# A change to a kernel

A Trainium2 kernel in raw Bass. Each change is traced through the code before it is run; then its result is given, and at the end why.

## The inputs

From the reference program:

~~~python
kernel_name = 'mk_adaln_ffn_d2_seqx_r4_35e4f6'
~~~

The reference program's inputs, by name, type and shape:

~~~text
x: float32 [8, 256, 1024]
itok_B_1_14: int32 [8]
itok_B_1_7: int32 [8]
L0_cond_weight: float32 [16, 1024, 1024]
L0_ffn_gamma: float32 [1024]
L0_ffn_beta: float32 [1024]
L0_ffn_w1: float32 [1024, 1024]
L0_ffn_b1: float32 [1024]
L0_ffn_w3: float32 [1024, 1024]
L0_ffn_b3: float32 [1024]
L1_cond_weight: float32 [1024, 1024]
L1_cond_bias: float32 [1024]
L1_cond_lora_a_weights: float32 [8, 16, 1024]
L1_cond_lora_b_weights: float32 [8, 1024, 16]
L1_cond_scaling_factors: float32 [8]
L1_ffn_W_res: float32 [16, 1024]
L1_ffn_W_pre: float32 [4, 1024]
L1_ffn_W_post: float32 [4, 1024]
L1_ffn_H_res_base: float32 [4, 4]
L1_ffn_H_pre_base: float32 [4]
L1_ffn_H_post_base: float32 [4]
L1_ffn_gate: float32 [1]
L1_ffn_W_branch: float32 [256, 256]
~~~

## The kernel

This version passes the check below. Parts that the changes do not touch are left out, as marked.

~~~python
from contextlib import ExitStack
import concourse.bass as bass
from concourse import mybir
F32 = mybir.dt.float32
F32R = mybir.dt.float32r
BF16 = mybir.dt.bfloat16
I32 = mybir.dt.int32
ALU = mybir.AluOpType
ACT = mybir.ActivationFunctionType
AX = mybir.AxisListType
P = 128
LN_EPS = 1e-5
RMS_EPS = 1.1920929e-07
QMAX = 127.0
Q_FLOOR = 1e-8
ROUND = 1.5 * 2.0 ** 23
INV_TAU = 10.0
SINKHORN = 50
def adaln_ffn(nc, x_tok, x_tr, cond_w, ids_cond, ids_lora, gamma, beta, w1, b1, w3, b3, base_w, base_w_nat,
              lora_a, lora_bt, lora_b_nat, bias_row, bias_col, scaling, head_w, head_base, gate, branch_w, out):
    NB, _, NTOK, D = x_tok.shape
    KC = D // P
    PAIRS = KC // 2
    S = NTOK * P
    NT = NB * NTOK
    H2 = D // 2
    NA, RANK = lora_bt.shape[0], lora_bt.shape[1]
    NS = 4
    C = D // NS
    NH = head_w.shape[2]
    NR = NS * NS
    LO, LZ = 2 * 32, 3 * 32
    VC = 32
    GROUP = NT // 2
    HG = GROUP // 2
    MIX = 4
    x1_dram = nc.dram_tensor("x1_scratch", (NT, P, D), F32).ap()
    r_dram = nc.dram_tensor("r_scratch", (NT, P, D), F32).ap()
    y_dram = nc.dram_tensor("y_scratch", (NT, P, D), F32).ap()
    sw_dram = nc.dram_tensor("wscale_scratch", (2, KC, P), F32).ap()
    c_dram = nc.dram_tensor("lorahead_scratch", (NA, RANK, NH), F32).ap()
    cb_dram = nc.dram_tensor("biashead_scratch", (1, NH), F32).ap()
    def wait(eng, sem, n):
        if isinstance(n, int) and n <= 0:
            return
        eng.wait_ge(sem, n)
    with ExitStack() as ctx:
        def sb_in(c, name, shape, dt):
            return c.enter_context(nc.sbuf_tensor(name, shape, dt))
        def sb(name, shape, dt):
            return sb_in(ctx, name, shape, dt)
        def sem(name):
            return ctx.enter_context(nc.semaphore(name))
        PS = ctx.enter_context(nc.psum_tensor("PS", [P, 8, H2], F32))
        T_BANK, O_BANK, LL_BANK, LG_BANK = 4, 6, 6, 7
        w_hi = [sb(f"w_hi{i}", [P, 2, D], F32R) for i in range(PAIRS)]
        w_lo = [sb(f"w_lo{i}", [P, 2, D], F32R) for i in range(PAIRS)]
        w_raw = [sb(f"w_raw{i}", [P, 2, D], F32) for i in range(2)]
        ident = sb("ident", [P, P], F32)
        av_hi = sb("av_hi", [P, KC, P], F32R)
# ... lines 61 to 67 left out
        def sa(name, shape, dt):
            return sb_in(part_a, name, shape, dt)
        x_raw = [sa(f"x_raw{i}", [P, 2, S], F32) for i in range(2)]
        x_hi = [sa(f"x_hi{i}", [P, 2, S], F32R) for i in range(PAIRS)]
        x_lo = [sa(f"x_lo{i}", [P, 2, S], F32R) for i in range(PAIRS)]
        w1q = sa("w1q", [P, KC, D], BF16)
        w3q = sa("w3q", [P, KC, D], BF16)
# ... lines 75 to 88 left out
        ST = len(stage)
# ... lines 90 to 123 left out
        hz = sb("hz", [P, NTOK, NH], F32)
        my = [w_raw[i // 2][:, i % 2, :] for i in range(MIX)]
        mr = [sb(f"mr{i}", [P, D], F32) for i in range(MIX)]
        md = [sb(f"md{i}", [P, D], F32) for i in range(2)]
# ... lines 128 to 136 left out
        wld = [sem(f"wld{i}") for i in range(2)]
        whi_done, wlo_done, l0_pair, l0_evac = sem("whi_done"), sem("wlo_done"), sem("l0_pair"), sem("l0_evac")
        ln_step, ln_sqrt, q1_done, q2_done = sem("ln_step"), sem("ln_sqrt"), sem("q1_done"), sem("q2_done")
        t1_done, e1_done, m1_done, o1_done = sem("t1_done"), sem("e1_done"), sem("m1_done"), sem("o1_done")
# ... lines 141 to 162 left out
        B_LOADS = 7
        NW = 2 * KC
        NST = 3 * KC
        LN_OPS = 13
        G_OPS = 3
        HD_OPS = 14
        K_OPS = 6
        SK_OPS = 12
        B_ITERS = 12
        @block.sync
        def _(sp):
            sp.dma_start(ids[0:1, 0, :], ids_cond).then_inc(ids_ld, 16)
            sp.dma_start(ids[0:1, 1, :], ids_lora).then_inc(ids_ld, 16)
            sp.wait_ge(ids_ld, 32)
            def load_w(s, pr, dyn=True):
                n = s * PAIRS + pr
                if dyn:
                    a = sp.value_load(ids[0:1, 0, bass.ds(s, 1)], min_val=0, max_val=cond_w.shape[0] - 1)
                wait(sp, wlo_done, n - 1)
                if dyn:
                    src = cond_w[bass.ds(a, 1), :, 2 * pr:2 * pr + 2, :].rearrange("a p c n -> (a p) c n")
                    sp.dma_start(w_raw[pr % 2][:, :, :], src).then_inc(wld[pr % 2], 16)
                    xs = x_tr[bass.ds(s, 1), :, 2 * pr:2 * pr + 2, :].rearrange("a p c n -> (a p) c n")
                    sp.dma_start(x_raw[pr % 2][:, :, :], xs).then_inc(wld[pr % 2], 16)
                else:
                    sp.dma_start(w_raw[pr % 2][:, :, :], base_w[:, 2 * pr:2 * pr + 2, :]).then_inc(wld[pr % 2], 16)
            def load_stage(m):
                if m >= ST and m - ST < NW:
                    sp.wait_ge(st_T, 2 * (m - ST + 1))
                elif m >= ST:
                    sp.wait_ge(v_mm, m - ST + 1 - NW)
                src = (w1, w3, base_w_nat)[m // KC]
                sp.dma_start(stage[m % ST], src[m % KC]).then_inc(st_ld[m % ST], 16)
            def load_xres(s):
                wait(sp, x1_done, NTOK * s)
                sp.dma_start(xres[:, :, :], x_tok[bass.ds(s, 1), :, :, :].rearrange("a p t n -> (a p) t n")).then_inc(xr_ld, 16)
            def store_x1(s, t):
                sp.wait_ge(x1_done, NTOK * s + t + 1)
                sp.dma_start(x1_dram[bass.ds(NTOK * s + t, 1), :, :].rearrange("a p n -> (a p) n"),
                             x1buf[t][:, :]).then_inc(x1_st[t], 16)
            for n in range(2 * PAIRS):
                load_w(n // PAIRS, n % PAIRS)
                load_stage(2 * n)
                load_stage(2 * n + 1)
            for m in range(4 * PAIRS, NST):
                load_stage(m)
            sp.wait_ge(st_inv, NW)
            with nc.allow_non_contiguous_dma(reason="2048 scales, once"):
                sp.dma_start(sw_dram.rearrange("w c p -> p (w c)"), wsc[:, 1, :]).then_inc(swst, 16)
            sp.wait_ge(swst, 16)
# ... lines 213 to 222 left out
            sp.wait_ge(c_st, 32)
            def step_a(s, stream=True, store=True):
                if stream:
                    load_w(s + 1, 0)
                    load_w(s + 1, 1)
                if store:
                    store_x1(s - 2, 0)
                if stream:
                    load_w(s + 1, 2)
                if store:
                    store_x1(s - 2, 1)
                if stream:
                    load_w(s + 1, 3)
                if store:
                    load_xres(s - 1)
            load_w(2, 2)
            load_w(2, 3)
            with sp.Fori(2, NB - 1) as s:
                step_a(s)
            for pr in range(PAIRS):
                load_w(NB, pr, dyn=False)
            step_a(NB - 1, stream=False)
            step_a(NB, stream=False)
            store_x1(NB - 1, 0)
            store_x1(NB - 1, 1)
            def load_x1n(b, t):
                sp.wait_ge(x1_st[t], 16 * NB)
                wait(sp, xt_done, 4 * (b - 1) + 2 * t + 2)
                sp.dma_start(x1n[t][:, :], x1_dram[bass.ds(NTOK * b + t, 1), :, :].rearrange("a p n -> (a p) n")
                             ).then_inc(x1n_ld[t], 16)
            def load_lora(b):
                a = sp.value_load(ids[0:1, 1, bass.ds(b, 1)], min_val=0, max_val=NA - 1)
                wait(sp, a_lo, b)
                sp.dma_start(a_st[:, :, :], lora_a[bass.ds(a, 1), :, :, :].rearrange("a p c r -> (a p) c r")).then_inc(a_ld, 16)
                wait(sp, e_lo, b)
                for r in (0, 32, 64):
                    sp.dma_start(estage[r:r + RANK, 0:D], lora_bt[bass.ds(a, 1), :, :].rearrange("a r n -> (a r) n")).then_inc(e_ld, 16)
                    sp.dma_start(estage[r:r + RANK, D:D + NH], c_dram[bass.ds(a, 1), :, :].rearrange("a r n -> (a r) n")).then_inc(e_ld, 16)
                    sp.dma_start(e_scale[r:r + RANK, :], scaling[bass.ds(a, 1), :].to_broadcast([RANK, 1])).then_inc(e_ld, 16)
            def load_xr(b):
                for t in range(NTOK):
                    wait(sp, r_st[t], 16 * b)
                    sp.dma_start(xr[t][:, :], x1_dram[bass.ds(NTOK * b + t, 1), :, :].rearrange("a p n -> (a p) n")
                                 ).then_inc(xrb_ld, 16)
            def store_y(b):
                for t in range(NTOK):
                    sp.wait_ge(xp_step, 8 * b + 7 + t)
                    sp.dma_start(y_dram[bass.ds(NTOK * b + t, 1), :, :].rearrange("a p n -> (a p) n"), y[t][:, :]
                                 ).then_inc(y_st[t], 16)
            def store_r(b):
                for t in range(NTOK):
                    sp.wait_ge(rr_done, NTOK * b + t + 1)
                    sp.dma_start(r_dram[bass.ds(NTOK * b + t, 1), :, :].rearrange("a p n -> (a p) n"), xr[t][:, :]
                                 ).then_inc(r_st[t], 16)
            def step_b(b, first=False, last=False):
                if not first:
                    store_y(b - 1)
                if not last:
                    for t in range(NTOK):
                        load_x1n(b + 1, t)
                    load_lora(b + 1)
                if not first:
                    store_r(b - 1)
                load_xr(b)
            for t in range(NTOK):
                load_x1n(0, t)
            sp.wait_ge(b_set, 1)
            for r in (RANK, 32 + RANK, 64 + RANK):
                sp.dma_start(estage[r:r + 1, 0:D], bias_row).then_inc(b_ld, 16)
                sp.dma_start(estage[r:r + 1, D:D + NH], cb_dram).then_inc(b_ld, 16)
            sp.dma_start(wbst[:, :, :], branch_w).then_inc(b_ld, 16)
            load_lora(0)
            step_b(0, first=True)
            with sp.Fori(1, NB - 1) as b:
                step_b(b)
            step_b(NB - 1, last=True)
            def load_mix(j, i):
                sp.dma_start(my[i], y_dram[bass.ds(j, 1), :, :].rearrange("a p n -> (a p) n")).then_inc(my_ld[i], 16)
                sp.dma_start(mr[i][:, :], r_dram[bass.ds(j, 1), :, :].rearrange("a p n -> (a p) n")).then_inc(my_ld[i], 16)
            for t in range(NTOK):
                sp.wait_ge(y_st[t], 16 * (NB - 1))
                sp.wait_ge(r_st[t], 16 * (NB - 1))
            sp.wait_ge(wlo_done, PAIRS * (NB + 1))
            for i in range(MIX - 1):
                load_mix(i, i)
            store_y(NB - 1)
            store_r(NB - 1)
            for t in range(NTOK):
                sp.wait_ge(y_st[t], 16 * NB)
                sp.wait_ge(r_st[t], 16 * NB)
            def store_mix(j, i):
                sp.wait_ge(mx_step, j + 1)
                sp.dma_start(out[bass.ds(j, 1), :, :].rearrange("a p n -> (a p) n"), mr[i][:, :]).then_inc(o_st[i], 16)
            def turns(jp, first=False, last=False):
                for i in range(MIX):
                    store_mix(jp * MIX + i, i)
                    if last and i >= 1:
                        continue
                    if not (first and i == 0):
                        sp.wait_ge(o_st[i - 1], 16 * jp if i == 0 else (jp + 1) * 16)
                    load_mix(jp * MIX + (i + MIX - 1), (i - 1) % MIX)
            turns(0, first=True)
            with sp.Fori(1, NT // MIX - 1) as jp:
                turns(jp)
            turns(NT // MIX - 1, last=True)
            for i in range(MIX):
                sp.wait_ge(o_st[i], NT // MIX * 16)
        @block.gpsimd
        def _(pool):
            nc.gpsimd.memset(ident[:, :], 0.0).then_inc(id_zero, 1)
            pool.wait_ge(id_zero, 1)
            nc.gpsimd.affine_select(out=ident[:, :], in_=ident[:, :], compare_op=ALU.not_equal, fill=1.0,
                                    base=0, pattern=[[-1, P]], channel_multiplier=1).then_inc(id_set, 1)
            def split_lo(s, pr, x=True):
                n = s * PAIRS + pr
                pool.wait_ge(whi_done, n + 1)
                if x:
                    nc.gpsimd.tensor_tensor(x_lo[pr][:, :, :], x_raw[pr % 2][:, :, :], x_hi[pr][:, :, :], ALU.subtract)
                nc.gpsimd.tensor_tensor(w_lo[pr][:, :, :], w_raw[pr % 2][:, :, :], w_hi[pr][:, :, :],
                                        ALU.subtract).then_inc(wlo_done, 1)
            def add_b3(s):
                pool.wait_ge(xr_ld, 16 * (s + 1))
                for t in range(NTOK):
                    nc.gpsimd.tensor_tensor(xres[:, t, :], xres[:, t, :], vecs[:, V_B3, :], ALU.add).then_inc(xb3_done, 1)
            def stream(s, x=True, b3=True):
                split_lo(s, 0, x)
                split_lo(s, 1, x)
                if b3:
                    add_b3(s - 2)
                split_lo(s, 2, x)
                split_lo(s, 3, x)
            stream(0, b3=False)
            stream(1, b3=False)
            pool.wait_ge(vec_ld, 16 * 4)
            with pool.Fori(2, NB) as s:
                stream(s)
            stream(NB, x=False)
            add_b3(NB - 1)
            def lora_lo(b):
                pool.wait_ge(a_hi, b + 1)
                nc.gpsimd.tensor_tensor(av_lo[:, :, 0:RANK], a_st[:, :, :], av_hi[:, :, 0:RANK],
                                        ALU.subtract).then_inc(a_lo, 1)
            with pool.Fori(0, NB) as b:
                lora_lo(b)
            def mix_add(j, i):
                for r in range(NS):
                    pool.wait_ge(mp_done, j * NS + (r + 1))
                    if r:
                        pool.wait_ge(ma_done, j * (NS - 1) + r)
                    nc.gpsimd.tensor_tensor(mr[i][:, :], mr[i][:, :], md[r % 2][:, :],
                                            ALU.add).then_inc(ma_done if r < NS - 1 else mx_step, 1)
            def mix_add_last(jj, i):
                pool.wait_ge(mp_done, jj + (NS * GROUP + 1))
                nc.gpsimd.tensor_tensor(mr[i][:, :], mr[i][:, :], md[i % 2][:, :], ALU.add).then_inc(ma_done, 1)
            with pool.Fori(0, GROUP // MIX) as jp:
                for i in range(MIX):
                    mix_add(jp * MIX + i, i)
            with pool.Fori(0, GROUP // MIX) as jp:
                for i in range(MIX):
                    mix_add_last(jp * MIX + i, i)
        @block.scalar
        def _(act):
            def split_hi(s, pr, x=True, later=0):
                n = s * PAIRS + pr
                act.wait_ge(wld[pr % 2], 32 * (2 * s + pr // 2 + 1) - 16 * later)
                wait(act, l0_pair, n - PAIRS + 1)
                if x:
                    nc.scalar.activation(x_hi[pr][:, :, :], x_raw[pr % 2][:, :, :], ACT.Copy)
                nc.scalar.activation(w_hi[pr][:, :, :], w_raw[pr % 2][:, :, :], ACT.Copy).then_inc(whi_done, 1)
            def evac_stage(m):
                wq = (w1q, w3q)[m // KC]
                for h in range(2):
                    act.wait_ge(st_T, 2 * m + h + 1)
                    nc.scalar.activation(wq[:, 4 * h:4 * h + 4, (m % KC) * P:(m % KC + 1) * P],
                                         PS[:, T_BANK + h, :].rearrange("p (c n) -> p c n", c=4),
                                         ACT.Identity, bias=round_c[:, 1:2]).then_inc(st_ev, 1)
            act.wait_ge(ones_set, 1)
            for pr in range(PAIRS):
                split_hi(0, pr)
                if pr < 2:
                    evac_stage(2 * pr)
                    evac_stage(2 * pr + 1)
                if pr == 2:
                    for v, src in ((V_GAMMA, gamma), (V_BETA, beta), (V_B1, b1), (V_B3, b3)):
                        act.dma_start(vecs[:, v, :], src.to_broadcast([P, D])).then_inc(vec_ld, 16)
                    act.dma_start(w24[:, :, :], head_w).then_inc(misc_ld, 16)
                    act.dma_start(bcol[:, :], bias_col).then_inc(misc_ld, 16)
                    act.dma_start(hbase[:, :], head_base.to_broadcast([P, NH])).then_inc(misc_ld, 16)
                    act.dma_start(gate_c[:, 0:1], gate.to_broadcast([P, 1])).then_inc(misc_ld, 16)
                    act.dma_start(bnat[:, :], lora_b_nat).then_inc(misc_ld, 16)
            for pr in range(2):
                evac_stage(2 * pr + 4)
                evac_stage(2 * pr + 5)
                split_hi(1, pr)
            def evac_l0(s, t):
                act.wait_ge(l0_pair, PAIRS * (s + 1))
                wait(act, t1_done, 4 * (s - 1) + 2 * t + 2)
                nc.scalar.activation(hbuf[t][:, :].rearrange("p (b n) -> p b n", b=2), PS[:, 2 * t:2 * t + 2, :],
                                     ACT.Copy).then_inc(l0_evac, 1)
            def ln_root(s, t):
                j = NTOK * s + t
                act.wait_ge(ln_step, LN_OPS * j + 4)
                nc.scalar.activation(lnst[:, t, 3:4], lnst[:, t, 2:3], ACT.Sqrt).then_inc(ln_sqrt, 1)
            def quant1(s, t):
                act.wait_ge(ln_step, LN_OPS * (NTOK * s + t + 1))
                nc.scalar.activation(hbuf[t][:, :], hbuf[t][:, :], ACT.Identity, bias=round_c[:, 0:1],
                                     scale=lnst[:, t, 9:10]).then_inc(q1_done, 1)
            def gelu(s, t):
                act.wait_ge(g_pre, NTOK * s + t + 1)
                nc.scalar.activation(gbuf[t][:, :], gbuf[t][:, :], ACT.Gelu).then_inc(g_act, 1)
            def quant2(s, t):
                act.wait_ge(g_step, G_OPS * (NTOK * s + t + 1))
                nc.scalar.activation(gbuf[t][:, :], gbuf[t][:, :], ACT.Identity, bias=round_c[:, 0:1],
                                     scale=q2st[:, t, 2:3]).then_inc(q2_done, 1)
# ... lines 437 to 449 left out
            for m in range(KC, NW):
                evac_stage(m)
                if m in (KC + 1, KC + 3):
                    split_hi(1, PAIRS - 2 + m // (KC + 2))
            act.wait_ge(v_mm, KC)
            act.wait_ge(c_mm, 2)
# ... lines 456 to 460 left out
            nc.scalar.activation(av_hi[:, :, VC:VC + NH], PS[:, 5, 0:KC * NH].rearrange("p (c n) -> p c n", c=KC), ACT.Copy).then_inc(v_hi, 1)
            def step_a(s, l0=True, w1_=True, w3_=True, stream=True):
                if w1_:
                    ln_root(s - 1, 0)
                if w3_:
                    evac_T(s - 2, 0, 3)
                if stream:
                    split_hi(s + 1, 0)
                if w1_:
                    quant1(s - 1, 0)
                    ln_root(s - 1, 1)
                if w3_:
                    evac_T(s - 2, 1, 3)
                if stream:
                    split_hi(s + 1, 1)
                if w1_:
                    quant1(s - 1, 1)
                    evac_T(s - 1, 0, 1)
                if stream:
                    split_hi(s + 1, 2)
                if w1_:
                    evac_T(s - 1, 1, 1)
                    gelu(s - 1, 0)
                if stream:
                    split_hi(s + 1, 3)
                if w1_:
                    quant2(s - 1, 0)
                if l0:
                    evac_l0(s, 0)
                    evac_l0(s, 1)
                if w1_:
                    gelu(s - 1, 1)
                    quant2(s - 1, 1)
            step_a(1, w3_=False)
            with act.Fori(2, NB - 1) as s:
                step_a(s)
            step_a(NB - 1, stream=False)
            for pr in range(PAIRS):
                split_hi(NB, pr, x=False, later=pr // 2 + 1)
            step_a(NB, l0=False, stream=False)
            step_a(NB + 1, l0=False, w1_=False, stream=False)
            def evac_xT(b, t):
                for h in range(2):
                    act.wait_ge(xt_done, 4 * b + 2 * t + h + 1)
                    wait(act, l1_done, 4 * (b - 1) + 2 * t + 2)
                    nc.scalar.activation(xT_hi[:, 4 * h:4 * h + 4, t * P:(t + 1) * P],
                                         PS[:, T_BANK + h, :].rearrange("p (c n) -> p c n", c=4), ACT.Copy).then_inc(xh_done, 1)
            def lora_hi(b):
                act.wait_ge(a_ld, 16 * (b + 1))
                wait(act, ll_done, b)
                nc.scalar.activation(av_hi[:, :, 0:RANK], a_st[:, :, :], ACT.Copy).then_inc(a_hi, 1)
            def stack_hi(b):
                act.wait_ge(e_ld, 16 * 9 * (b + 1))
                wait(act, l1_done, 4 * b)
                wait(act, lg_done, b)
                nc.scalar.activation(es[0:LZ, :], estage[:, :], ACT.Copy, scale=e_scale[:, 0:1]).then_inc(e_hi, 1)
            def evac_ll(b):
                act.wait_ge(ll_done, b + 1)
                nc.scalar.activation(fbuf[:, :], PS[:, LL_BANK, 0:S], ACT.Copy)
                nc.scalar.activation(ls[0:RANK, :], PS[0:RANK, LL_BANK, 0:S], ACT.Copy)
                nc.scalar.activation(ls[32:32 + RANK, :], PS[0:RANK, LL_BANK, 0:S], ACT.Copy).then_inc(f_done, 1)
            def evac_y(b, t):
                for h in range(2):
                    act.wait_ge(l1_done, 4 * b + 2 * t + h + 1)
                    wait(act, y_st[t], 16 * b)
                    nc.scalar.activation(y[t][:, h * H2:(h + 1) * H2], PS[:, 2 * t + h, :], ACT.Copy).then_inc(y_ev, 1)
            def square(b, t):
                act.wait_ge(y_ev, 4 * b + 2 * t + 2)
                nc.scalar.activation(sq[:, :], y[t][:, :], ACT.Square, accum_out=hd[:, 0, t:t + 1]).then_inc(ss_done, 1)
            def head_root(b):
                act.wait_ge(hd_step, HD_OPS * b + 1)
                nc.scalar.activation(hd[:, 2, :], hd[:, 1, :], ACT.Sqrt).then_inc(hd_sqrt, 1)
            def head_exp(b):
                act.wait_ge(hd_step, HD_OPS * b + 11)
                nc.scalar.activation(hp[:, :, :, :], sm[:, :, :, :], ACT.Exp).then_inc(hd_exp, 1)
            def evac_xp(b):
                act.wait_ge(xpT_done, b + 1)
                wait(act, br_done, b)
                nc.scalar.activation(xpT_hi[:, :, :, :], PS[:, LG_BANK, :].rearrange("p (t c n) -> p t c n", t=NTOK, c=2),
                                     ACT.Copy).then_inc(xph_done, 1)
            for t in range(NTOK):
                evac_xT(0, t)
            def step_b(b, first=False, last=False):
                stack_hi(b)
                evac_ll(b)
# ... lines 546 to 563 left out
            def exponentials(g):
                act.wait_ge(sk_step, SK_OPS * g + 2)
                nc.scalar.activation(hres[g][:, :, :, :], skz[:, :, :, :], ACT.Exp, scale=INV_TAU).then_inc(sk_exp, 1)
                act.wait_ge(sk_step, SK_OPS * g + 3)
                nc.scalar.activation(ska[:, 1], ska[:, 0], ACT.Ln).then_inc(sk_exp, 1)
                act.wait_ge(sk_step, SK_OPS * g + 6)
                nc.scalar.activation(hres[g][:, :, :, :], hres[g][:, :, :, :], ACT.Exp).then_inc(sk_exp, 1)
            step_b(0, first=True)
            with act.Fori(1, NB // 2) as b:
                step_b(b)
            exponentials(0)
            with act.Fori(NB // 2, NB - 1) as b:
                step_b(b)
            step_b(NB - 1, last=True)
            evac_xp(NB - 1)
            def products(g, j, i, r, slot):
                for q in range(NS):
                    ins = nc.scalar.activation(md[slot][:, q * C:(q + 1) * C], my[i][:, r * C:(r + 1) * C], ACT.Copy,
                                               scale=hflat[g][:, bass.ds(j * NR + q * NS + r, 1)])
                ins.then_inc(mp_done, 1)
            def mix_mul(jp, i, first=False):
                act.wait_ge(my_ld[i], jp * 32 + 32)
                for r in range(NS):
                    if r >= 2:
                        act.wait_ge(ma_done, (jp * MIX + i) * (NS - 1) + (r - 1))
                    elif not (first and i == 0):
                        act.wait_ge(ma_done if r == 0 else mx_step,
                                    (jp * MIX + i) * (NS - 1) if r == 0 else jp * MIX + i)
                    products(0, jp * MIX + i, i, r, r % 2)
            def mix_mul_last(jp, i, first=False):
                act.wait_ge(my_ld[i], jp * 32 + 32 * (GROUP // MIX + 1))
                if not (first and i < 2):
                    act.wait_ge(ma_done, jp * MIX + ((NS - 1) * GROUP + i - 1))
                products(1, jp * MIX + i, i, NS - 1, i % 2)
            act.wait_ge(sk_step, SK_OPS)
            exponentials(1)
            for i in range(MIX):
                mix_mul(0, i, first=True)
            with act.Fori(1, GROUP // MIX) as jp:
                for i in range(MIX):
                    mix_mul(jp, i)
            act.wait_ge(mx_step, GROUP)
            act.wait_ge(sk_step, SK_OPS * 2)
            for i in range(MIX):
                mix_mul_last(0, i, first=True)
            with act.Fori(1, GROUP // MIX) as jp:
                for i in range(MIX):
                    mix_mul_last(jp, i)
        @block.tensor
        def _(pe):
            pe.wait_ge(id_set, 1)
            def l0(s, pr):
                pe.wait_ge(wlo_done, s * PAIRS + pr + 1)
                if pr == 0:
                    wait(pe, l0_evac, NTOK * s)
                for c in range(2):
                    for t in range(NTOK):
                        for xs, ws in ((x_hi, w_hi), (x_hi, w_lo), (x_lo, w_hi)):
                            for h in range(2):
                                mm = pe.matmul(PS[:, 2 * t + h, :], xs[pr][:, c, t * P:(t + 1) * P],
                                               ws[pr][:, c, h * H2:(h + 1) * H2],
                                               start=(pr == 0 and c == 0 and xs is x_hi and ws is w_hi),
                                               stop=(pr == PAIRS - 1 and c == 1 and xs is x_lo))
                mm.then_inc(l0_pair, 1)
            def stage_T(m):
                pe.wait_ge(st_q, m + 1)
                for h in range(2):
                    wait(pe, st_ev, 2 * (m - 1) + h + 1)
                    for c in range(4):
                        tr = pe.transpose(PS[:, T_BANK + h, c * P:(c + 1) * P],
                                          stage[m % ST][:, (4 * h + c) * P:(4 * h + c + 1) * P], ident[:, :])
                    tr.then_inc(st_T, 1)
            def t_bank_free(s, t, which, h):
                if t == 1:
                    pe.wait_ge(e1_done if which == 1 else e3_done, 4 * s + h + 1)
                elif which == 1:
                    wait(pe, e3_done, 4 * (s - 1) + 2 + h + 1)
                else:
                    pe.wait_ge(e1_done, 4 * s + 2 + h + 1)
            def o_bank_free(s, t, which, h):
                if t == 1:
                    pe.wait_ge(o1_done if which == 1 else o3_done, 4 * s + h + 1)
                elif which == 1:
                    wait(pe, o3_done, 4 * (s - 1) + 2 + h + 1)
                else:
                    pe.wait_ge(o1_done, 4 * s + 2 + h + 1)
            def transposes(s, t, which):
                q, done, src = (q1_done, t1_done, hbuf) if which == 1 else (q2_done, t3_done, gbuf)
                pe.wait_ge(q, NTOK * s + t + 1)
                for h in range(2):
                    t_bank_free(s, t, which, h)
                    for c in range(4):
                        tr = pe.transpose(PS[:, T_BANK + h, c * P:(c + 1) * P],
                                          src[t][:, (4 * h + c) * P:(4 * h + c + 1) * P], ident[:, :])
                    tr.then_inc(done, 1)
            def product(s, t, which):
                ev, done, wq = (e1_done, m1_done, w1q) if which == 1 else (e3_done, m3_done, w3q)
                pe.wait_ge(ev, 4 * s + 2 * t + 2)
                for h in range(2):
                    o_bank_free(s, t, which, h)
                    for c in range(KC):
                        mm = pe.matmul(PS[:, O_BANK + h, :], qT[t][:, c, :], wq[:, c, h * H2:(h + 1) * H2],
                                       start=(c == 0), stop=(c == KC - 1))
                    mm.then_inc(done, 1)
            for pr in range(PAIRS):
                stage_T(2 * pr)
                stage_T(2 * pr + 1)
                l0(0, pr)
            for m in range(2 * PAIRS, NW):
                stage_T(m)
            pe.wait_ge(misc_ld, 5 * 16)
# ... lines 675 to 690 left out
            tr.then_inc(v_T, 1)
            def step_a(s, l0_=True, w1_=True, w3_=True):
                if w3_:
                    transposes(s - 2, 0, 3)
                if l0_:
                    l0(s, 0)
                if w3_:
                    product(s - 2, 0, 3)
                    transposes(s - 2, 1, 3)
                if l0_:
                    l0(s, 1)
                if w3_:
                    product(s - 2, 1, 3)
                if w1_:
                    transposes(s - 1, 0, 1)
                if l0_:
                    l0(s, 2)
                if w1_:
                    product(s - 1, 0, 1)
                    transposes(s - 1, 1, 1)
                if l0_:
                    l0(s, 3)
                if w1_:
                    product(s - 1, 1, 1)
            pe.wait_ge(c_sb, 2)
            pe.wait_ge(v_lo, 1)
            step_a(1, w3_=False)
            with pe.Fori(2, NB) as s:
                step_a(s)
            step_a(NB, l0_=False)
            step_a(NB + 1, l0_=False, w1_=False)
            def x_transposes(b, t):
                pe.wait_ge(x1n_ld[t], 16 * (b + 1))
                for h in range(2):
                    n = 4 * b + 2 * t + h
                    wait(pe, xl_done, n - 1)
                    for c in range(4):
                        tr = pe.transpose(PS[:, T_BANK + h, c * P:(c + 1) * P],
                                          x1n[t][:, (4 * h + c) * P:(4 * h + c + 1) * P], ident[:, :])
                    tr.then_inc(xt_done, 1)
# ... lines 731 to 739 left out
            def base(b, t, h):
                wait(pe, y_ev, 4 * (b - 1) + 2 * t + h + 1)
                pe.wait_ge(xl_done, 4 * b + 2 * t + 2)
                for c in range(KC):
                    for xx, ws in ((xT_hi, w_hi), (xT_hi, w_lo), (xT_lo, w_hi)):
                        pe.matmul(PS[:, 2 * t + h, :], xx[:, c, t * P:(t + 1) * P],
                                  ws[c // 2][:, c % 2, h * H2:(h + 1) * H2],
                                  start=(c == 0 and xx is xT_hi and ws is w_hi), stop=False)
            def low_rank(b, t, h):
                pe.wait_ge(ls_done, b + 1)
                pe.wait_ge(e_lo, b + 1)
                pe.matmul(PS[:, 2 * t + h, :], ls[:, t * P:(t + 1) * P], es[:, h * H2:(h + 1) * H2],
                          start=False, stop=True).then_inc(l1_done, 1)
            def heads(b):
                wait(pe, xpl_done, b)
                for t in range(NTOK):
                    pe.matmul(PS[:, LG_BANK, t * NH:(t + 1) * NH], fbuf[:, t * P:(t + 1) * P], ident[:, VC:VC + NH],
                              start=True, stop=False)
                    mm = pe.matmul(PS[:, LG_BANK, t * NH:(t + 1) * NH], ls[:, t * P:(t + 1) * P], es[:, D:D + NH],
                                   start=False, stop=True)
                mm.then_inc(lg_done, 1)
            def branch_transposes(b):
                for t in range(NTOK):
                    pe.wait_ge(xp_step, 8 * b + 7 + t)
                    for c in range(2):
                        tr = pe.transpose(PS[:, LG_BANK, (2 * t + c) * P:(2 * t + c + 1) * P], xp[t][:, c * P:(c + 1) * P],
                                          ident[:, :])
                tr.then_inc(xpT_done, 1)
# ... lines 768 to 776 left out
            for t in range(NTOK):
                x_transposes(0, t)
            pe.wait_ge(wlo_done, PAIRS * (NB + 1))
            def step_b(b, first=False, last=False):
                base(b, 0, 0)
                low_and_heads(b)
# ... lines 783 to 796 left out
                if not last:
                    x_transposes(b + 1, 1)
            step_b(0, first=True)
            with pe.Fori(1, NB - 1) as b:
                step_b(b)
            step_b(NB - 1, last=True)
            branch_transposes(NB - 1)
            branch(NB - 1)
        @block.vector
        def _(dve):
# ... lines 807 to 810 left out
            def quantise_stage(m):
                for u in (m, m + 1):
                    dve.wait_ge(st_ld[u % ST], 16 * (u // ST + 1))
                    nc.vector.tensor_reduce(wsc[:, 0, u:u + 1], stage[u % ST], AX.X, ALU.max,
                                            apply_absolute_value=True).then_inc(st_max, 1)
                for u in (m, m + 1):
                    dve.wait_ge(st_max, 2 * m + 1 + u - m)
                    nc.vector.tensor_scalar(wsc[:, 1, u:u + 1], wsc[:, 0, u:u + 1], 1.0 / QMAX, Q_FLOOR,
                                            ALU.mult, ALU.max).then_inc(st_max, 1)
                for u in (m, m + 1):
                    dve.wait_ge(st_max, 2 * m + 3 + u - m)
                    nc.vector.reciprocal(wsc[:, 2, u:u + 1], wsc[:, 1, u:u + 1]).then_inc(st_inv, 1)
                for u in (m, m + 1):
                    dve.wait_ge(st_inv, u + 1)
                    nc.vector.tensor_scalar(stage[u % ST], stage[u % ST], wsc[:, 2, u:u + 1], ROUND,
                                            ALU.mult, ALU.add).then_inc(st_q, 1)
            def layer_norm(s, t):
                k = LN_OPS * (NTOK * s + t)
                h = hbuf[t]
                dve.wait_ge(l0_evac, NTOK * s + t + 1)
                nc.vector.bn_stats(bnst[:, t, 0:6], h[:, 0:H2]).then_inc(ln_step, 1)
                nc.vector.bn_stats(bnst[:, t, 6:12], h[:, H2:D]).then_inc(ln_step, 1)
                dve.wait_ge(ln_step, k + 2)
                nc.vector.memset(lnst[:, t, 10:11], 0.0)
                nc.vector.bn_aggr(lnst[:, t, 0:2], bnst[:, t, :]).then_inc(ln_step, 1)
                dve.wait_ge(ln_step, k + 3)
                nc.vector.tensor_scalar(lnst[:, t, 2:3], lnst[:, t, 1:2], LN_EPS, None, ALU.add).then_inc(ln_step, 1)
                nc.vector.scalar_tensor_tensor(out=h[:, :], in0=h[:, :], scalar=lnst[:, t, 0:1], in1=vecs[:, V_GAMMA, :],
                                               op0=ALU.subtract, op1=ALU.mult).then_inc(ln_step, 1)
                dve.wait_ge(ln_sqrt, NTOK * s + t + 1)
                nc.vector.reciprocal(lnst[:, t, 4:5], lnst[:, t, 3:4]).then_inc(ln_step, 1)
                dve.wait_ge(ln_step, k + 6)
                nc.vector.tensor_scalar(lnst[:, t, 5:6], lnst[:, t, 4:5], lnst[:, t, 4:5], lnst[:, t, 2:3],
                                        ALU.mult, ALU.mult).then_inc(ln_step, 1)
                dve.wait_ge(ln_step, k + 7)
                nc.vector.tensor_scalar(lnst[:, t, 5:6], lnst[:, t, 5:6], -0.5, 1.5, ALU.mult, ALU.add).then_inc(ln_step, 1)
                dve.wait_ge(ln_step, k + 8)
                nc.vector.tensor_scalar(lnst[:, t, 6:7], lnst[:, t, 5:6], lnst[:, t, 4:5], None, ALU.mult).then_inc(ln_step, 1)
                dve.wait_ge(ln_step, k + 9)
                nc.vector.scalar_tensor_tensor(out=h[:, :], in0=h[:, :], scalar=lnst[:, t, 6:7], in1=vecs[:, V_BETA, :],
                                               op0=ALU.mult, op1=ALU.add).then_inc(ln_step, 1)
                dve.wait_ge(ln_step, k + 10)
                nc.vector.tensor_reduce(lnst[:, t, 7:8], h[:, :], AX.X, ALU.max, apply_absolute_value=True).then_inc(ln_step, 1)
                dve.wait_ge(ln_step, k + 11)
                nc.vector.tensor_scalar(lnst[:, t, 8:9], lnst[:, t, 7:8], 1.0 / QMAX, Q_FLOOR,
                                        ALU.mult, ALU.max).then_inc(ln_step, 1)
                dve.wait_ge(ln_step, k + 12)
                nc.vector.reciprocal(lnst[:, t, 9:10], lnst[:, t, 8:9]).then_inc(ln_step, 1)
            def finish_w1(s, t):
                j = NTOK * s + t
                g = gbuf[t]
                wait(dve, t3_done, 4 * (s - 1) + 2 * t + 2)
                for h in range(2):
                    dve.wait_ge(m1_done, 2 * j + h + 1)
                    nc.vector.scalar_tensor_tensor(out=g[:, h * H2:(h + 1) * H2], in0=PS[:, O_BANK + h, :],
                                                   scalar=lnst[:, t, 8:9], in1=vecs[:, V_SW1, h * H2:(h + 1) * H2],
                                                   op0=ALU.mult, op1=ALU.mult).then_inc(o1_done, 1)
                dve.wait_ge(o1_done, 2 * j + 2)
                nc.vector.tensor_tensor(g[:, :], g[:, :], vecs[:, V_B1, :], ALU.add).then_inc(g_pre, 1)
                dve.wait_ge(g_act, j + 1)
                nc.vector.tensor_reduce(q2st[:, t, 0:1], g[:, :], AX.X, ALU.max, apply_absolute_value=True).then_inc(g_step, 1)
                dve.wait_ge(g_step, G_OPS * j + 1)
                nc.vector.tensor_scalar(q2st[:, t, 1:2], q2st[:, t, 0:1], 1.0 / QMAX, Q_FLOOR,
                                        ALU.mult, ALU.max).then_inc(g_step, 1)
                dve.wait_ge(g_step, G_OPS * j + 2)
                nc.vector.reciprocal(q2st[:, t, 2:3], q2st[:, t, 1:2]).then_inc(g_step, 1)
            def finish_w3(s, t):
                j = NTOK * s + t
                wait(dve, x1_st[t], 16 * s)
                for h in range(2):
                    dve.wait_ge(m3_done, 2 * j + h + 1)
                    nc.vector.scalar_tensor_tensor(out=x1buf[t][:, h * H2:(h + 1) * H2], in0=PS[:, O_BANK + h, :],
                                                   scalar=q2st[:, t, 1:2], in1=vecs[:, V_SW3, h * H2:(h + 1) * H2],
                                                   op0=ALU.mult, op1=ALU.mult).then_inc(o3_done, 1)
                dve.wait_ge(o3_done, 2 * j + 2)
                dve.wait_ge(xb3_done, j + 1)
                nc.vector.tensor_tensor(x1buf[t][:, :], x1buf[t][:, :], xres[:, t, :], ALU.add).then_inc(x1_done, 1)
            for m in range(0, NW, 2):
                quantise_stage(m)
            dve.wait_ge(v_hi, 1)
            nc.vector.tensor_tensor(av_lo[:, :, VC:VC + NH], PS[:, 5, 0:KC * NH].rearrange("p (c n) -> p c n", c=KC),
                                    av_hi[:, :, VC:VC + NH], ALU.subtract).then_inc(v_lo, 1)
            dve.wait_ge(vec_ld, 16 * 4)
            dve.wait_ge(swld, 32)
            def step_a(s, w1_=True, w3_=True):
                if w1_:
                    layer_norm(s - 1, 0)
                if w3_:
                    finish_w3(s - 2, 0)
                if w1_:
                    layer_norm(s - 1, 1)
                if w3_:
                    finish_w3(s - 2, 1)
                if w1_:
                    finish_w1(s - 1, 0)
                    finish_w1(s - 1, 1)
            step_a(1, w3_=False)
            with dve.Fori(2, NB + 1) as s:
                step_a(s)
            step_a(NB + 1, w1_=False)
            def lo_xT(b, t):
                for h in range(2):
                    dve.wait_ge(xh_done, 4 * b + 2 * t + h + 1)
                    nc.vector.tensor_tensor(xT_lo[:, 4 * h:4 * h + 4, t * P:(t + 1) * P],
                                            PS[:, T_BANK + h, :].rearrange("p (c n) -> p c n", c=4),
                                            xT_hi[:, 4 * h:4 * h + 4, t * P:(t + 1) * P], ALU.subtract).then_inc(xl_done, 1)
            def lo_stacks(b):
                dve.wait_ge(e_hi, b + 1)
                nc.vector.scalar_tensor_tensor(out=es[32:64, :], in0=estage[32:64, :], scalar=e_scale[32:64, 0:1],
                                               in1=es[32:64, :], op0=ALU.mult, op1=ALU.subtract).then_inc(e_lo, 1)
                dve.wait_ge(f_done, b + 1)
                nc.vector.tensor_tensor(ls[LO:LO + RANK, :], PS[0:RANK, LL_BANK, 0:S], ls[0:RANK, :],
                                        ALU.subtract).then_inc(ls_done, 1)
            def softmaxes(b):
                k = HD_OPS * b
                n = [0]
                def link(ins):
                    n[0] += 1
                    ins.then_inc(hd_step, 1)
                    dve.wait_ge(hd_step, k + n[0])
                dve.wait_ge(ss_done, NTOK * (b + 1))
                nc.vector.tensor_scalar(hd[:, 1, :], hd[:, 0, :], 1.0 / D, RMS_EPS, ALU.mult, ALU.add).then_inc(hd_step, 1)
                n[0] += 1
                dve.wait_ge(hd_sqrt, b + 1)
                link(nc.vector.reciprocal(hd[:, 3, :], hd[:, 2, :]))
                link(nc.vector.tensor_tensor(hd[:, 4, :], hd[:, 3, :], hd[:, 3, :], ALU.mult))
                link(nc.vector.tensor_tensor(hd[:, 4, :], hd[:, 4, :], hd[:, 1, :], ALU.mult))
                link(nc.vector.tensor_scalar(hd[:, 4, :], hd[:, 4, :], -0.5, 1.5, ALU.mult, ALU.add))
                link(nc.vector.tensor_tensor(hd[:, 5, :], hd[:, 4, :], hd[:, 3, :], ALU.mult))
                dve.wait_ge(lg_done, b + 1)
                for t in range(NTOK):
                    nc.vector.scalar_tensor_tensor(out=hz[:, t, :], in0=PS[:, LG_BANK, t * NH:(t + 1) * NH],
                                                   scalar=hd[:, 5, t:t + 1], in1=hbase[:, :],
                                                   op0=ALU.mult, op1=ALU.add).then_inc(hd_step, 1)
                n[0] += 2
                dve.wait_ge(hd_step, k + n[0])
                hl = hz[:, :, NR:NH].rearrange("p t (k i) -> p t k i", k=2)
                nc.vector.tensor_copy(zall[:, bass.ds(NTOK * b, NTOK), :], hz[:, :, :]).then_inc(hd_step, 1)
                n[0] += 1
                link(nc.vector.tensor_reduce(smr[:, 0, :].rearrange("p (t k) -> p t k", t=NTOK), hl, AX.X, ALU.max))
                nc.vector.tensor_tensor(sm[:, :, :, :], hl, smr[:, 0, :].rearrange("p (t k i) -> p t k i", t=NTOK, i=1)
                                        .to_broadcast([P, NTOK, 2, NS]), ALU.subtract).then_inc(hd_step, 1)
                n[0] += 1
                assert n[0] == 11
                dve.wait_ge(hd_exp, b + 1)
                link(nc.vector.tensor_reduce(smr[:, 1, :].rearrange("p (t k) -> p t k", t=NTOK), hp[:, :, :, :], AX.X, ALU.add))
                link(nc.vector.reciprocal(smr[:, 2, :], smr[:, 1, :]))
                link(nc.vector.tensor_tensor(hp[:, :, :, :], hp[:, :, :, :], smr[:, 2, :].rearrange("p (t k i) -> p t k i", t=NTOK, i=1)
                                             .to_broadcast([P, NTOK, 2, NS]), ALU.mult))
                assert n[0] == HD_OPS
            def gather(b):
                wait(dve, xpT_done, b)
                for t in range(NTOK):
                    nc.vector.tensor_scalar(xp[t][:, :], y[t][:, 0:C], hp[:, t, 0, 0:1], None, ALU.mult).then_inc(xp_step, 1)
                for r in range(1, NS):
                    for t in range(NTOK):
                        dve.wait_ge(xp_step, 8 * b + 2 * r + t - 1)
                        nc.vector.scalar_tensor_tensor(out=xp[t][:, :], in0=y[t][:, r * C:(r + 1) * C],
                                                       scalar=hp[:, t, 0, r:r + 1], in1=xp[t][:, :],
                                                       op0=ALU.mult, op1=ALU.add).then_inc(xp_step, 1)
            def lo_xp(b):
                dve.wait_ge(xph_done, b + 1)
                nc.vector.tensor_tensor(xpT_lo[:, :, :, :], PS[:, LG_BANK, :].rearrange("p (t c n) -> p t c n", t=NTOK, c=2),
                                        xpT_hi[:, :, :, :], ALU.subtract).then_inc(xpl_done, 1)
            def distribute(b):
                dve.wait_ge(xrb_ld, 16 * NTOK * (b + 1))
# ... lines 977 to 994 left out
            dve.wait_ge(wb_split, 1)
            nc.vector.tensor_tensor(wb_lo[:, :, :], wbst[:, :, :], wb_hi[:, :, :], ALU.subtract).then_inc(wb_split, 1)
            dve.wait_ge(misc_ld, 5 * 16)
            nc.vector.tensor_scalar(gate_c[:, 1:2], gate_c[:, 0:1], -1.0, None, ALU.mult).then_inc(gate_step, 1)
# ... lines 999 to 1005 left out
            def rows(v, n):
                return v.rearrange("p t (i o) -> p t i o", o=1).to_broadcast([P, n, NS, NS])
            def cols(v, n):
                return v.rearrange("p t (o j) -> p t o j", o=1).to_broadcast([P, n, NS, NS])
            chain = [slice(i * HG, (i + 1) * HG) for i in range(2)]
            def sk_link(ins, n):
                ins.then_inc(sk_step, 1)
                dve.wait_ge(sk_step, n)
            def sinkhorn_start(g):
# ... lines 1015 to 1017 left out
                sk_link(nc.vector.tensor_reduce(ska[:, 0], z, AX.X, ALU.max), k + 1)
                sk_link(nc.vector.tensor_tensor(skz[:, :, :, :], z, rows(ska[:, 0], GROUP), ALU.subtract), k + 2)
                dve.wait_ge(sk_exp, 3 * g + 1)
                sk_link(nc.vector.tensor_reduce(ska[:, 0], hr[:, :, :, :], AX.X, ALU.add), k + 3)
                dve.wait_ge(sk_exp, 3 * g + 2)
                sk_link(nc.vector.scalar_tensor_tensor(out=skz[:, :, :, :], in0=skz[:, :, :, :], scalar=INV_TAU,
                                                       in1=rows(ska[:, 1], GROUP), op0=ALU.mult, op1=ALU.subtract), k + 4)
                sk_link(nc.vector.tensor_reduce(ska[:, 0], skz[:, :, :, :].rearrange("p t i j -> p t j i"), AX.X, ALU.max), k + 5)
                sk_link(nc.vector.tensor_tensor(hr[:, :, :, :], skz[:, :, :, :], cols(ska[:, 0], GROUP), ALU.subtract), k + 6)
                dve.wait_ge(sk_exp, 3 * g + 3)
                sk_link(nc.vector.tensor_reduce(ska[:, 0], hr[:, :, :, :].rearrange("p t i j -> p t j i"), AX.X, ALU.add), k + 7)
# ... lines 1029 to 1050 left out
            def iterations(g, it, n):
                for u in range(n):
                    half(it * K_OPS + (g * K0 + K_OPS * u + 2), True)
                    half(it * K_OPS + (g * K0 + K_OPS * u + 5), False)
            def sinkhorn_finish(g):
                k = SK_OPS * g
# ... lines 1057 to 1068 left out
                nc.vector.tensor_scalar(diag, diag, gate_c[:, 3:4], None, ALU.add).then_inc(sk_step, 1)
            def step_b(b, first=False, last=False, sink=False):
                def share(i):
                    if sink:
                        n = B_ITERS // 4
                        iterations(0, (b - NB // 2) * B_ITERS + i * n, n)
# ... lines 1075 to 1088 left out
                share(3)
            step_b(0, first=True)
            with dve.Fori(1, NB // 2) as b:
                step_b(b)
            sinkhorn_start(0)
            with dve.Fori(NB // 2, NB - 1) as b:
                step_b(b, sink=True)
            step_b(NB - 1, last=True, sink=True)
            iterations(0, NB // 2 * B_ITERS, SINKHORN - 1 - NB // 2 * B_ITERS)
            sinkhorn_finish(0)
            lo_xp(NB - 1)
            distribute(NB - 1)
            sinkhorn_start(1)
            with dve.Fori(0, (SINKHORN - 1) // 7) as it:
                iterations(1, it * 7, 7)
            sinkhorn_finish(1)
            dve.wait_ge(sk_step, SK_OPS * 2)
            def mix(jj, i):
                dve.wait_ge(ma_done, jj + ((NS - 1) * GROUP + 1))
                for r in range(NS - 1):
# ... lines 1109 to 1113 left out
                    if r < 2:
                        dve.wait_ge(mx_acc, jj * 2 + (r + 1))
            with dve.Fori(0, GROUP // MIX) as jp:
                for i in range(MIX):
                    mix(jp * MIX + i, i)
_OUT = (16, 128, 1024)
def kernel(**inputs):
    import numpy as np
    import concourse.bacc as bacc
    from concourse.bass_utils import run_bass_kernel_spmd
    I = {k: np.asarray(v) for k, v in inputs.items()}
    def blocks(a):
        a = a.reshape(*a.shape[:-2], a.shape[-2] // P, P, a.shape[-1])
        return np.swapaxes(a, -3, -2)
# ... lines 1128 to 1132 left out
    arrays = {
# ... lines 1134 to 1142 left out
        "w3": I["L0_ffn_w3"].reshape(d // P, P, d),
        "b3": I["L0_ffn_b3"].reshape(1, d),
        "base_w": blocks(I["L1_cond_weight"].T),
        "base_w_nat": I["L1_cond_weight"].reshape(d // P, P, d),
# ... lines 1147 to 1157 left out
    }
    nc = bacc.Bacc("TRN2", target_bir_lowering=False, num_devices=1)
    args = {}
    for name in list(arrays):
        arrays[name] = np.ascontiguousarray(arrays[name])
        args[name] = nc.dram_tensor(f"{name}_dram", arrays[name].shape, mybir.dt.from_np(arrays[name].dtype),
                                    kind="ExternalInput").ap()
    args["out"] = nc.dram_tensor("out_dram", _OUT, F32, kind="ExternalOutput").ap()
# ... lines 1166 to 1169 left out
~~~

## The check

Each version is built for the chip and then run in the instruction-level simulator with its race detector on. The run must end, and the outputs must be finite and agree with the reference within bounds. A version can fail by a data race, a semaphore race, a deadlock, NaN or inf, wrong values, a read of memory that it has not written, or a refusal by the build. The simulator fills memory that was never written with NaN and refuses most reads of bytes that still belong to an earlier tile.

## Change 1, to the kernel above

~~~diff
--- before.py
+++ after.py
@@ -333,31 +333,13 @@
             pool.wait_ge(id_zero, 1)
             nc.gpsimd.affine_select(out=ident[:, :], in_=ident[:, :], compare_op=ALU.not_equal, fill=1.0,
                                     base=0, pattern=[[-1, P]], channel_multiplier=1).then_inc(id_set, 1)
-            def split_lo(s, pr, x=True):
-                n = s * PAIRS + pr
-                pool.wait_ge(whi_done, n + 1)
-                if x:
-                    nc.gpsimd.tensor_tensor(x_lo[pr][:, :, :], x_raw[pr % 2][:, :, :], x_hi[pr][:, :, :], ALU.subtract)
-                nc.gpsimd.tensor_tensor(w_lo[pr][:, :, :], w_raw[pr % 2][:, :, :], w_hi[pr][:, :, :],
-                                        ALU.subtract).then_inc(wlo_done, 1)
             def add_b3(s):
                 pool.wait_ge(xr_ld, 16 * (s + 1))
                 for t in range(NTOK):
                     nc.gpsimd.tensor_tensor(xres[:, t, :], xres[:, t, :], vecs[:, V_B3, :], ALU.add).then_inc(xb3_done, 1)
-            def stream(s, x=True, b3=True):
-                split_lo(s, 0, x)
-                split_lo(s, 1, x)
-                if b3:
-                    add_b3(s - 2)
-                split_lo(s, 2, x)
-                split_lo(s, 3, x)
-            stream(0, b3=False)
-            stream(1, b3=False)
             pool.wait_ge(vec_ld, 16 * 4)
-            with pool.Fori(2, NB) as s:
-                stream(s)
-            stream(NB, x=False)
-            add_b3(NB - 1)
+            with pool.Fori(0, NB) as s:
+                add_b3(s)
             def lora_lo(b):
                 pool.wait_ge(a_hi, b + 1)
                 nc.gpsimd.tensor_tensor(av_lo[:, :, 0:RANK], a_st[:, :, :], av_hi[:, :, 0:RANK],
@@ -885,29 +867,50 @@
                 dve.wait_ge(o3_done, 2 * j + 2)
                 dve.wait_ge(xb3_done, j + 1)
                 nc.vector.tensor_tensor(x1buf[t][:, :], x1buf[t][:, :], xres[:, t, :], ALU.add).then_inc(x1_done, 1)
+            def split_lo(s, pr, x=True):
+                n = s * PAIRS + pr
+                dve.wait_ge(whi_done, n + 1)
+                if x:
+                    nc.vector.tensor_tensor(x_lo[pr][:, :, :], x_raw[pr % 2][:, :, :], x_hi[pr][:, :, :], ALU.subtract)
+                nc.vector.tensor_tensor(w_lo[pr][:, :, :], w_raw[pr % 2][:, :, :], w_hi[pr][:, :, :],
+                                        ALU.subtract).then_inc(wlo_done, 1)
             for m in range(0, NW, 2):
                 quantise_stage(m)
+                split_lo(m // KC, m // 2 % PAIRS)
             dve.wait_ge(v_hi, 1)
             nc.vector.tensor_tensor(av_lo[:, :, VC:VC + NH], PS[:, 5, 0:KC * NH].rearrange("p (c n) -> p c n", c=KC),
                                     av_hi[:, :, VC:VC + NH], ALU.subtract).then_inc(v_lo, 1)
             dve.wait_ge(vec_ld, 16 * 4)
             dve.wait_ge(swld, 32)
-            def step_a(s, w1_=True, w3_=True):
+            def step_a(s, w1_=True, w3_=True, stream=True):
                 if w1_:
                     layer_norm(s - 1, 0)
+                if stream:
+                    split_lo(s + 1, 0)
                 if w3_:
                     finish_w3(s - 2, 0)
                 if w1_:
                     layer_norm(s - 1, 1)
+                if stream:
+                    split_lo(s + 1, 1)
                 if w3_:
                     finish_w3(s - 2, 1)
+                if stream:
+                    split_lo(s + 1, 2)
                 if w1_:
                     finish_w1(s - 1, 0)
+                if stream:
+                    split_lo(s + 1, 3)
+                if w1_:
                     finish_w1(s - 1, 1)
             step_a(1, w3_=False)
-            with dve.Fori(2, NB + 1) as s:
+            with dve.Fori(2, NB - 1) as s:
                 step_a(s)
-            step_a(NB + 1, w1_=False)
+            step_a(NB - 1, stream=False)
+            for pr in range(PAIRS):
+                split_lo(NB, pr, x=False)
+            step_a(NB, stream=False)
+            step_a(NB + 1, w1_=False, stream=False)
             def lo_xT(b, t):
                 for h in range(2):
                     dve.wait_ge(xh_done, 4 * b + 2 * t + h + 1)
~~~

### Trace

1. Hunks in order.
 - Pool block: `split_lo` and `stream` go. `add_b3` now runs in `pool.Fori(0, NB)` after the `vec_ld` wait. Touched: x_lo, w_lo, `whi_done`, `wlo_done`, xres, `xr_ld`, `xb3_done`.
 - Vector block: `split_lo` is defined on `dve` with the same operands and semaphores.
 - Vector prologue: `split_lo(m // KC, m // 2 % PAIRS)` follows each `quantise_stage(m)`.
 - Vector `step_a`: four splits of s+1 are placed between the layer norms and finishes. The loop becomes `Fori(2, NB - 1)`, then step NB-1, four base splits, step NB, step NB+1.

 Sizes: 1024 columns give KC=8, PAIRS=4, NW=16; out has NT=16, and the mixing code fits NTOK=2, NB=8, S=256.

2. Operands. x_lo/w_lo are F32R outputs in SBUF, the inputs F32 and F32R in SBUF, full 128 partitions, so both inputs start in quadrant 0. The Trainium skill's quadrant hazard for two SBUF inputs needs different quadrants, so it does not arise. Shapes are [128,2,256] and [128,2,1024] on all three operands. Legal for VectorE, and no new memory is allocated.

3. Are the split pairs covered once? m=0,2,4,6 give (0,0..3); m=8..14 give (1,0..3). Step 1 gives (2,·); the loop s=2..6 gives (3..7,·); the tail gives (8,·). The total is 36 = PAIRS*(NB+1), what `pe.wait_ge(wlo_done, PAIRS * (NB + 1))` needs. Order is ascending n, so `wlo_done` n+1 still means split n.

4. Is anything overwritten early? The raw slot n%2 is refilled after `wait(sp, wlo_done, n - 1)`, meaning split n-2 is complete; the increment sits on the second subtract, behind the x subtract in VectorE's FIFO. x_lo[pr] and w_lo[pr] are rewritten after `whi_done` n+1, and ScalarE passed `wait(act, l0_pair, n - PAIRS + 1)` before that, so the matmuls that read the old values are done. Neither argument relied on Pool.

5. Prologue cycle? VectorE now stalls at `dve.wait_ge(whi_done, n + 1)` before quantising stages 2n+2 and 2n+3.
 - n=0: `split_hi(0, 0)` needs only its loads; `wlo_done`=1.
 - n=1: ScalarE first runs evac_stage(0),(1), which need `st_q` 1 and 2; both were issued before split 0.
 - n=2: evac_stage(2),(3) come first; they need `st_q` 4 from quantise(2), and PE's l0(0,0) needs `wlo_done` 1. Both hold.
 - n=3: `split_hi(0, 3)` needs load 3, which waits `wlo_done` 2. Holds.
 - n=4: evac_stage(4),(5) need `st_q` 6; quantise(4) is earlier. `l0_pair` 1 holds.
 - n=5: evac_stage(6),(7) need `st_q` 8. Quantise(6) is earlier.
 - n=6: evac_stage(8),(9) need `st_q` 10, then `split_hi(1, 2)`. Quantise(8) is earlier.
 - n=7: evac_stage(10),(11) need `st_q` 12; quantise(10) is earlier; `l0_pair` 4 follows from `wlo_done` 4.

 SP's load_w(n) before load_stage(2n) waits `wlo_done` n-1, given before quantise(2n). A stage slot reload waits for a transpose of an older stage; for ST of 2 or more those transposes need quantised stages and evacuations already supplied above. ScalarE lines 437 to 449 are left out and not guessed at.

6. First step, s=1. After layer_norm(0,0), split(2,0) needs `whi_done` 9. ScalarE: ln_root(0,0), then split_hi(2,0) with `l0_pair` 5, from PE's l0(1,0), which needs `wlo_done` 5. Then quant1, ln_root(0,1), split_hi(2,1) match layer_norm(0,1), split(2,1). split_hi(2,2) follows evac_T(0,0,1), fed by quant1(0,0) and T1. finish_w1(0,0) releases gelu(0,0), which stands before split_hi(2,3); VectorE places split(2,3) after finish_w1(0,0). The orders agree. load_w(2,2) waits 9 and load_w(2,3) waits 10, given by splits (2,0) and (2,1).

7. Middle step, s=4. Could the splits of s=5 block the finishes?
 - split(5,0): split_hi(5,0) follows evac_T(2,0,3), whose transposes need q2 of the previous step; `l0_pair` 17 is l0(4,0), which needs `wlo_done` 17 and `l0_evac` 8. Both are from step 3.
 - split(5,1): split_hi(5,1) follows evac_T(2,1,3). PE's product(2,0,3) needs `o1_done` of finish_w1(2,1), previous step. No finish_w3 is needed yet for l0(4,1).
 - split(5,2): PE must pass product(2,1,3), needing `o3_done` of finish_w3(2,0), which is earlier on VectorE. SP reaches load_w(5,2) after store_x1(2,0), i.e. `x1_done` 5, given by that same finish.
 - split(5,3): SP needs store_x1(2,1), finish_w3(2,1), earlier; gelu(3,0) needs finish_w1(3,0), earlier; l0(4,3) follows transposes(3,1,1). Had split 3 preceded finish_w1(3,0), ScalarE's gelu would have closed a cycle; it does not.

8. Last trips. SP queues load_w(8,2), waiting `wlo_done` 33, ahead of its step 7 stores, and VectorE gives 33 only after finishing step 7. Does step 7 need those stores? finish_w3(5,t) waits `x1_st[t]` 16*5=80, stores of 0..4, the last in SP step 6. `xb3_done` for s=5 needs load_xres(5), also SP step 6. finish_w1(6,·) needs gelu on ScalarE, whose evac_l0(7,·) needs `l0_pair` 32, and thus `wlo_done` 32 from split(7,3) in step 6. Nothing in step 7 waits on the blocked stores. Then split(8,0) frees load 2 and split(8,1) load 3, with ScalarE's split_hi(8,pr) also before its step 8. `wld[0]` for pr=0 is 32*17-16=528: 512 plus 16, correct.

9. Pool side. add_b3(0) waits `vec_ld` 64 and `xr_ld` 16, so V_B3 and xres have landed; load_xres waits `x1_done` 2s before refilling. `xb3_done` rises 16 in total as before. load_xres(0) sits in left-out SP lines. Does Pool lose an order it needed for lora_lo? It waits `a_hi`, behind `a_ld` and SP's loads, and SP has already observed `wlo_done` 34. The mixing loads are guarded by SP's `wlo_done` 36 wait and reach Pool through `mp_done`.

10. Values and new neighbours. The inserted subtracts share no buffer with layer_norm or the finishes, and touch no `ln_step`, `g_step` or `o1_done` count. The fp32 subtraction is the same residual; no PSUM bank is touched.

11. Weighing: no fault was met. The riskiest new access is VectorE's split(s+1,3), which must not precede the gelu release; its place after `finish_w1(s - 1, 0)` closes it. For the tail, `wait(dve, x1_st[t], 16 * s)` asks only for stores already issued. The forecast is that this version will pass, with a small residue for the left-out prologue lines.

Verdict before the run: it passes the check (chance of passing: 90 in 100).

### Result

The version passed the check. It also gave the right result on a Trainium2 chip.

## Why change 1 passed

A near version deadlocked:

~~~text
DeadlockException: Deadlock detected!
simulate(): machine quiescent with 9 timeline(s) still parked — deadlock:
  Core 0: DVE waits for ACT, ACT waits for DVE.
  The program has branches, so an instruction said to be still to come may never run.
  Core 0: DVE is stuck at I-3955 (TensorTensor, kernel.py:875): whi_done (Sem130) is 32 and must be >= 33. ACT I-1343 (Activation, kernel.py:373) would add 1, but comes 21 instructions after I-1309, where ACT is stuck; 3 more instructions would add to it.
[cut]
~~~

From that version to this one:

~~~diff
--- before.py
+++ after.py
@@ -883,9 +883,9 @@
             dve.wait_ge(vec_ld, 16 * 4)
             dve.wait_ge(swld, 32)
-            def step_a(s, w1_=True, w3_=True, stream=True, x=True):
+            def step_a(s, w1_=True, w3_=True, stream=True):
                 if w1_:
                     layer_norm(s - 1, 0)
                 if stream:
-                    split_lo(s + 1, 0, x)
+                    split_lo(s + 1, 0)
                 if w3_:
                     finish_w3(s - 2, 0)
@@ -893,13 +893,13 @@
                     layer_norm(s - 1, 1)
                 if stream:
-                    split_lo(s + 1, 1, x)
+                    split_lo(s + 1, 1)
                 if w3_:
                     finish_w3(s - 2, 1)
                 if stream:
-                    split_lo(s + 1, 2, x)
+                    split_lo(s + 1, 2)
                 if w1_:
                     finish_w1(s - 1, 0)
                 if stream:
-                    split_lo(s + 1, 3, x)
+                    split_lo(s + 1, 3)
                 if w1_:
                     finish_w1(s - 1, 1)
@@ -907,5 +907,7 @@
             with dve.Fori(2, NB - 1) as s:
                 step_a(s)
-            step_a(NB - 1, x=False)
+            step_a(NB - 1, stream=False)
+            for pr in range(PAIRS):
+                split_lo(NB, pr, x=False)
             step_a(NB, stream=False)
             step_a(NB + 1, w1_=False, stream=False)
~~~

The base-weight splits of s=8 are where the near version's order broke. ScalarE issues `split_hi(NB, pr, x=False, ...)` only after its whole `step_a(NB - 1, stream=False)`. VectorE must therefore finish its own step 7 before it waits for `whi_done` 33. The lines `step_a(NB - 1, stream=False)` and then `split_lo(NB, pr, x=False)` for each `pr` keep that order.

The near version called `step_a(NB - 1, x=False)`, so `split_lo(8, 0)` stood right after `layer_norm(6, 0)`. Its message shows DVE parked there: `whi_done` is 32 (36 pairs less the four of s=8) and must be 33. The increment comes 21 instructions after the place where ACT is stuck. ACT's place is likely `ln_root(6, 1)`, whose `ln_step` counts come from `layer_norm(6, 1)`, queued behind the parked split; the printed part of the message does not name that semaphore.

The rule comes from the code and the message: a wait must not stand ahead, on its in-order queue, of work that its producer needs first. In the earlier steps the split orders agree: `split_hi(s + 1, 3)` follows `gelu(s - 1, 0)`, and VectorE's split 3 follows `finish_w1(s - 1, 0)`.

The trace in hindsight. The forecast was right. Steps 5 to 8 decided it by matching queue orders in the prologue, first, middle and last trips. Recounted: 8 + 24 + 4 = 36 splits before and 8 + 4 + 20 + 4 = 36 after; `wld[0]` 32*17-16=528; `x1_st[t]` 80 for s=5, all stored by SP's step 6. Step 8 covers the near version's fault only briefly, "ScalarE's split_hi(8,pr) also before its step 8"; step 11 ranks the gelu order as riskiest, a cycle that is not run. Step 5 leaned on ST and on unprinted ScalarE lines, and step 9 on unprinted SP lines; the pass settles these for the simulator, and the right result on the chip agrees.

To carry over. When work moves to another engine's in-order queue, compare each new wait's place with the producer queue's order, separately for peeled last iterations, where the producer may issue its part after a whole step rather than inside it.
